# A change to a kernel

A Trainium2 kernel in raw Bass. Each change is traced through the code before it is run; then its result is given, and at the end why.

## The inputs

From the reference program:

~~~python
kernel_name = 'mk_conv_attn_hybrid_d2_conv_nchw128_r4_3943ef'
~~~

The reference program's inputs, by name, type and shape:

~~~text
x: float32 [16, 32, 16, 16]
L0_conv_weight_comp: float32 [32, 169]
L0_conv_kpe: float32 [1, 1, 51, 51]
L1_attn_Wq: float32 [32, 32]
L1_attn_bq: float32 [32]
L1_attn_Wk: float32 [32, 32]
L1_attn_bk: float32 [32]
L1_attn_Wv: float32 [32, 32]
L1_attn_bv: float32 [32]
L1_attn_Wo: float32 [32, 32]
L1_attn_bo: float32 [32]
L1_attn_Ws: float32 [32, 1]
L1_attn_bs: float32 [1]
L1_ffn_ffn_w1: float32 [33, 19, 32, 128]
L1_ffn_ffn_b1: float32 [33, 19, 128]
L1_ffn_ffn_w2: float32 [33, 19, 128, 32]
L1_ffn_ffn_b2: float32 [33, 19, 32]
L1_ffn_wq: float32 [33, 19, 32, 32]
L1_ffn_wk: float32 [33, 19, 32, 32]
L1_ffn_wv: float32 [33, 19, 32, 32]
L1_ffn_wo: float32 [33, 19, 32, 32]
L1_ffn_attn_mask: bool [33, 19]
L1_ffn_ffn_mask: bool [33, 19]
~~~

## The kernel

This version passes the check below. Parts that the changes do not touch are left out, as marked.

~~~python
import numpy as np
import concourse.bass as bass
from concourse import mybir
from contextlib import ExitStack
F32 = mybir.dt.float32
BF16 = mybir.dt.bfloat16
I32 = mybir.dt.int32
U32 = mybir.dt.uint32
U8 = mybir.dt.uint8
U16 = mybir.dt.uint16
ALU = mybir.AluOpType
ACT = mybir.ActivationFunctionType
AX = mybir.AxisListType
P = 128
B, C, HW = 16, 32, 16
S = HW * HW
NH = S // P
NG = B * C // P
GB = B // NG
KS = 51
R = KS // 2
YH = P // HW
# ... lines 23 to 29 left out
NOPS, NSTEPS, HID = 19, 33, 128
SCALE = float(np.float32(1.0 / np.sqrt(C)))
DECAY = float(np.exp(np.float32(-0.1)))
NEG = -1e30
# ... lines 34 to 46 left out
def constants():
    ident = np.eye(P, dtype=np.float32)
# ... lines 49 to 55 left out
    rows = np.arange(P)
# ... lines 57 to 59 left out
    rank = np.tile(NOPS - np.arange(NOPS, dtype=np.float32), (P, 1))
    c = {"constf": np.concatenate([blk.reshape(P, -1), col.reshape(P, -1), same.astype(np.float32), stepcode, rank], axis=1)}
    i = np.arange(S)[:, None]
    j = np.arange(S)[None, :]
# ... lines 64 to 71 stand in the diff
            chunk[k, q, k, q] = 1
    gather = np.repeat(chunk.transpose(1, 0, 2, 3), C, axis=0)
    c["gather"] = gather.reshape(P, NV * C)
    c["chosen"] = np.repeat(np.repeat(np.eye(NV, dtype=np.float32), GB, axis=0), C, axis=1)
# ... lines 76 to 78 left out
def build(nc, d):
    with ExitStack() as ctx:
        def sb(name, shape, dt=F32):
            return ctx.enter_context(nc.sbuf_tensor(name, shape, dt))
        def sem(name):
            return ctx.enter_context(nc.semaphore(name))
        constf = sb("constf", [P, NG * C + NG * B + P + NSTEPS + NOPS])
        ident = sb("ident", [P, P])[:, :]
# ... lines 87 to 94 left out
        stepcode = part(constf, NSTEPS)[0:NOPS, :]
# ... lines 96 to 107 stand in the diff
        xcc = sb("xcc", [P, C, NH, B])
# ... lines 109 to 124 left out
        dev = sb("dev", [P, NH * B])
# ... lines 126 to 131 stand in the diff
        sqT = sb("sqT", [P, NG, S])
# ... lines 133 to 138 left out
        hT = sb("hT", [P, NG, S])
        outT = sb("outT", [P, NG, S])
        qT = sb("qT", [P, NG, S])
        v = sb("v", [P, NH, B, C])
# ... lines 143 to 157 stand in the diff
        wl2 = sb("wl2", [C, GB * C + C + 1])
# ... lines 159 to 173 left out
        dmax = sb("dmax", [1, 1])
# ... lines 175 to 181 stand in the diff
        code = sb("code", [NOPS, NSTEPS])
# ... lines 183 to 187 left out
        top = sb("top", [1, 1])
# ... lines 189 to 204 stand in the diff
        s_gather, s_chosen, s_spread = sem("gather_loaded"), sem("chosen_loaded"), sem("spread_loaded")
        s_tabi, s_tabmove = sem("step_table_ready"), sem("step_table_moved")
        s_wA, s_wF, s_out = sem("step_attn_weights_loaded"), sem("step_ffn_weights_loaded"), sem("out_stored")
        s_dve = sem("dve_chain")
        s_zero = sem("pool_constants_written")
        s_filtD, s_filtP = sem("filter_rows_by_dve"), sem("filter_rows_by_pool")
        s_toep, s_toepA, s_toepD = sem("toeplitz_in_psum"), sem("toeplitz_copied_by_act"), sem("toeplitz_copied_by_dve")
        s_mean, s_xc, s_sq, s_vh, s_vhs, s_vp, s_std, s_rstd = (sem(n) for n in (
            "mean_in_psum", "x_centred", "x_squared", "half_vars_in_psum", "half_vars_copied", "vars_in_psum",
            "deviation_ready", "rstd_ready"))
        s_conv, s_convA, s_convD = sem("conv_in_psum"), sem("conv_scaled_by_act"), sem("conv_scaled_by_dve")
        s_lnc, s_lns, s_lnv, s_lnd, s_ln = (sem(n) for n in (
            "half_centred", "half_squared", "variance_ready", "ln_deviation_ready", "half_normed"))
        s_bd, s_bdv, s_spk, s_negm, s_vb = (sem(n) for n in (
            "block_weights_ready", "value_weights_ready", "spikes_ready", "mask_ready", "v_bias_added"))
        s_cen, s_rc, s_rq, s_rv, s_rd, s_ri1, s_ri2, s_ri3, s_rb, s_hlo, s_hhi, s_row0 = (sem(n) for n in (
            "centring_matrix_ready", "group_centred_in_psum", "group_squared", "group_variance_in_psum", "group_deviation_ready",
# ... lines 222 to 237 stand in the diff
                return
# ... lines 239 to 249 stand in the diff
        CBANK = (2, 2, 3, 3, 2, 3, 0, 1)
        CDRAIN = "AADDADAD"
        TOKENS = (4, 6)
# ... lines 253 to 256 left out
        CONVT = "DD"
# ... lines 258 to 266 stand in the diff
        K_PRE = K_WVO + 2
        K_CUR = K_PRE + NH
        K_Q = K_CUR + 1
        K_V = K_Q + 2 * NG
        K_CNT = K_V + NG
        K_RES = K_CNT + 1
        K_ATT = K_RES + NH
        STATIC = CONVT + PRE + RESY
        assert K_ATT + NG == len(STATIC)
        LATT = LPRE + ATTY
# ... lines 277 to 295 stand in the diff
                    n = count(who, self.owners[:k - RING + 1])
                    wait(pe, s_da if who == "A" else s_dd, self.a if who == "A" else self.d, n)
                elif k == 0:
                    wait(pe, s_da, self.a, 0)
                    wait(pe, s_dd, self.d, 0)
            def filled(self, eng, k):
                wait(eng, s_task, self.at, k + 1)
            def drained(self, eng, k):
                wait(eng, s_da, self.a, count("A", self.owners[:k]))
                wait(eng, s_dd, self.d, count("D", self.owners[:k]))
        st = Tasks(STATIC, y0=K_ATT)
        def rep(ap, n):
            p, m = ap.shape
            return ap.unsqueeze(1).broadcast_to([p, n, m])
        def flat(ap):
            names = "abcd"[:len(ap.shape) - 1]
            return ap.rearrange(f"p {' '.join(names)} -> p ({' '.join(names)})")
# ... lines 313 to 335 left out
        def _(sp):
            sp.dma_start(ident, d["identf"]).then_inc(s_id, 16)
            sp.dma_start(flat(wx[:, 0:1, :, :]), d["wx"][:, 0:NQ * HW]).then_inc(s_wx0, 16)
            sp.dma_start(flat(wx[:, 1:, :, :]), d["wx"][:, NQ * HW:]).then_inc(s_wx, 16)
# ... lines 340 to 344 left out
            sp.dma_start(flat(xin[:, :, :, :]).rearrange("p (h n) -> p h n", h=NH),
# ... lines 346 to 352 stand in the diff
            sp.wait_ge(s_tabi, 1)
# ... lines 354 to 358 left out
            reg_code, reg_op, reg_step, reg_kind, reg_r = (
# ... lines 360 to 386 left out
            for i in range(2):
                sp.wait_ge(s_fin, 2 * i + 1)
# ... lines 389 to 415 stand in the diff
            nc.gpsimd.memset(eps[:, :], 1e-5).then_inc(s_zero, 1)
            nc.gpsimd.memset(onesb[:, :], 1.0).then_inc(s_zero, 1)
# ... lines 418 to 429 stand in the diff
            for g in range(NG):
                wait(pool, s_da, 0, count("A", STATIC[:K_V + g + 1]))
# ... lines 432 to 446 stand in the diff
                pool.alloc_register("pool_" + n) for n in ("code", "op", "step", "kind", "round"))
            pool.reg_mov(reg_r, 1)
# ... lines 449 to 456 left out
                placed(nc.gpsimd, g).then_inc(s_ri3, 1)
# ... lines 458 to 469 stand in the diff
                pool.reg_alu(reg_kind, reg_code, 3, ALU.bitwise_and)
                b = pool.snap(reg_step, min_val=0, max_val=NSTEPS - 1)
# ... lines 472 to 479 stand in the diff
            pe.matmul(t.bank(k)[:, 0:cols], lhsT, rhs, start=True, stop=True).then_inc(s_task, 1)
        def transposed_pe(pe, k, src, h):
            st.fill_wait(pe, k)
            for g in range(NG):
                mm = pe.transpose(st.bank(k)[:, g * P:(g + 1) * P], flat(src[:, h, g * GB:(g + 1) * GB, :]), ident)
            mm.then_inc(s_task, 1)
        def strip(b):
            q = b % GB
# ... lines 488 to 572 stand in the diff
                for h in range(NH + 1):
                    if h:
                        pe.wait_ge(s_lnc, NH * n + h)
                    spare(SPAREB, SPARE)
            def spare(into, n):
                for i in range(n):
                    pe.matmul(into, ident[:, 0:P // 2].bitcast(BF16), constf[:, 0:2 * P].bitcast(BF16), start=True, stop=True)
            pe.wait_ge(s_zero, 1)
            for i in range(WARM):
                pe.matmul(bank[0][:, 0:2 * P], ones256[:, 0:P // 2].bitcast(BF16), ones256[:, :].bitcast(BF16), start=True, stop=True)
            def toeplitz(ck):
                for i in range(NT):
# ... lines 585 to 590 left out
                    if TBANK[n] in TBANK[:n]:
                        last = max(m for m in range(n) if TBANK[m] == TBANK[n])
# ... lines 593 to 665 left out
            for g in range(NG):
                mm = pe.matmul(st.bank(K_CUR)[0:B, 0:S], wsb[:, g, :], xt[:, g, :], start=(g == 0), stop=(g == NG - 1))
# ... lines 668 to 676 left out
            reg_att, reg_task, reg_da, reg_dd = (pe.alloc_register(n) for n in ("pe_att", "pe_task", "pe_da", "pe_dd"))
# ... lines 678 to 683 left out
            pe.reg_mov(reg_dd, count("D", STATIC))
            reg_code, reg_op, reg_step, reg_kind, reg_r = (
                pe.alloc_register("pe_" + n) for n in ("code", "op", "step", "kind", "round"))
            pe.reg_mov(reg_r, 1)
# ... lines 688 to 712 stand in the diff
                else:
                    pe.wait_ge(s_resD, g - 1)
                pe.matmul(bank[CENTREB[g]][:, 0:S], centre[:, :], outT[:, g, :], start=True, stop=True).then_inc(s_rc, 1)
            def variance(g):
                pe.wait_ge(s_rq, g + 1)
                for k in range(NV):
                    mm = pe.matmul(bank[VARB[g]][0:C, 0:C], gather[:, k, :], sqT[:, g, k * C:(k + 1) * C],
                                   start=(k == 0), stop=(k == NV - 1))
                mm.then_inc(s_rv, 1)
            def scale(g):
                if g == NG - 1:
                    pe.wait_ge(s_ri2, 1)
                else:
# ... lines 726 to 732 stand in the diff
# ... lines 733 to 740 left out
            scale(0)
            scale(1)
            variance(2)
# ... lines 744 to 750 stand in the diff
                with pe.If(pe.snap(reg_next) != 0):
                    pe.reg_alu(reg_loads, reg_r, 16, ALU.mult)
                    loads = pe.snap(reg_loads)
                    pe.wait_ge(s_wA, loads)
                    for i in range(2):
                        pe.matmul(bank[into[i]][:, 0:P], wa[:, i * GB * C:(i + 1) * GB * C],
                                  rep(wa[:, (2 * GB + i) * C:(2 * GB + i + 1) * C], NG), start=True, stop=True).then_inc(s_wp, 1)
            weight_products(FIRSTP)
            with pe.While(lambda: pe.snap(reg_code) < NONE):
# ... lines 760 to 815 left out
                with pe.If(kind >= 2):
                    att = pe.snap(reg_att)
                    t = Tasks(LATT, pe.snap(reg_task), pe.snap(reg_da), pe.snap(reg_dd))
                    wp = pe.snap(reg_wp)
                    wait(pe, s_bd2, wp, 2)
                    pe.wait_ge(s_hlo, 2)
                    pe.wait_ge(s_hhi, 2)
                    def ahead():
# ... lines 824 to 843 stand in the diff
                    token0_row()
                    weigh_pe(pe, att, t, len(LPRE), NG - 1)
                    k = K_HF + GB + 1
                    t.drained(pe, k - 1)
                    outputs(t, k, (0, 1))
                    t.drained(pe, k)
# ... lines 850 to 855 left out
                with pe.If(kind == 2):
                    b = pe.snap(reg_step, min_val=0, max_val=NSTEPS - 1)
                    att = pe.snap(reg_att)
# ... lines 859 to 862 left out
                    pe.wait_ge(s_da, da)
                    pe.wait_ge(s_dd, dd)
# ... lines 865 to 887 stand in the diff
            def ln_act():
# ... lines 889 to 891 left out
                for h in range(NH):
                    hb = slice(h * B, (h + 1) * B)
                    act.wait_ge(s_lnv, h + 1)
                    nc.scalar.activation(dev[:, hb], var[:, hb], ACT.Sqrt, bias=eps[:, :], scale=1.0 / C).then_inc(s_lnd, 1)
# ... lines 896 to 901 left out
            def scale_conv(j):
                act.wait_ge(s_conv, j + 1)
                for cg in (2 * j, 2 * j + 1):
                    if CDRAIN[cg] == "A":
                        nc.scalar.activation(convr[:, cg, :], bank[CBANK[cg]][:, (cg % 2) * S:(cg % 2 + 1) * S], ACT.Copy,
                                             scale=rstd[:, cg:cg + 1]).then_inc(s_convA, 1)
# ... lines 908 to 946 left out
            def copy_values(t, k, g):
                t.filled(act, k)
                nc.scalar.activation(v[:, :, g * GB:(g + 1) * GB, :].rearrange("p h b c -> p h (b c)"),
                                     t.bank(k)[:, 0:S].rearrange("p (h n) -> p h n", h=NH), ACT.Copy).then_inc(s_da, 1)
# ... lines 951 to 988 left out
            with act.While(lambda: act.snap(reg_code) < NONE):
# ... lines 990 to 1021 left out
                r = act.snap(reg_r)
# ... lines 1023 to 1034 stand in the diff
                    t = Tasks(LATTF, act.snap(reg_task))
# ... lines 1036 to 1048 left out
        def _(dve):
            chain = {"base": 0, "n": 0}
            def link(ins):
                chain["n"] += 1
                ins.then_inc(s_dve, 1)
                dve.wait_ge(s_dve, chain["base"] + chain["n"])
# ... lines 1055 to 1163 left out
            with dve.If(dve.snap(reg_u) != 0):
                with dve.Fori(0, LIF_BLOCKS) as _i:
                    with dve.If(dve.snap(reg_u) != 0):
                        chain["base"], chain["n"] = dve.snap(reg_c), 0
# ... lines 1168 to 1170 left out
# ... lines 1171 to 1177 stand in the diff
            nc.vector.tensor_tensor(negm[:, :, :], maskc[:, :, :], rep(spm[:, :], NH), ALU.add).then_inc(s_negm, 1)
# ... lines 1179 to 1188 stand in the diff
                                                AX.X, ALU.max, negate=True)
# ... lines 1190 to 1211 stand in the diff
# ... lines 1212 to 1214 left out
            def normed(g):
                dve.wait_ge(s_rb, g + 1)
                nc.vector.tensor_tensor(hT[:, g, :], bank[VARB[g]][:, S:2 * S], hT[:, g, :],
                                        ALU.mult).then_inc(s_hlo if g < 2 else s_hhi, 1)
# ... lines 1219 to 1227 left out
            reg_code, reg_op, reg_step, reg_kind, reg_r = (
# ... lines 1229 to 1243 left out
            reg_att, reg_task, reg_da, reg_dd = (dve.alloc_register(n) for n in ("dve_att", "dve_task", "dve_da", "dve_dd"))
            dve.reg_alu(reg_c, reg_c, chain["n"], ALU.add)
            dve.reg_mov(reg_att, B)
            reg_wp, reg_ffa, reg_ffd = (dve.alloc_register("dve_" + n) for n in ("weight_products", "ffn_act", "ffn_dve"))
            dve.reg_mov(reg_wp, 0)
            dve.reg_mov(reg_ffa, count("A", STATIC))
            dve.reg_mov(reg_ffd, count("D", STATIC))
            dve.reg_mov(reg_task, len(STATIC))
            dve.reg_mov(reg_da, count("A", STATIC))
# ... lines 1253 to 1275 stand in the diff
                    wp = dve.snap(reg_wp)
                    for i, (diagonal, scale) in enumerate(((bda, SCALE), (bdv, 1.0))):
                        dve.wait_ge(s_wp, wp + (i + 1))
                        block_diagonal(diagonal, bank[of[i]][:, 0:P], scale).then_inc(s_bd2, 1)
# ... lines 1280 to 1289 left out
            with dve.While(lambda: dve.snap(reg_code) < NONE):
# ... lines 1291 to 1338 left out
                with dve.If(kind >= 2):
                    att = dve.snap(reg_att)
                    chain["base"], chain["n"] = dve.snap(reg_c), 0
# ... lines 1342 to 1348 stand in the diff
                    b = dve.snap(reg_step, min_val=0, max_val=NSTEPS - 1)
                    chain["base"], chain["n"] = dve.snap(reg_c), 0
# ... lines 1351 to 1353 left out
                    normed_output(t, K_HF + GB, NG - 1, hT).then_inc(s_dd, 1)
# ... lines 1355 to 1377 left out
def kernel(**inputs):
# ... lines 1379 to 1385 left out
    def swapped(a):
        return _np.swapaxes(a, -1, -2)
    def tok(a):
        return a.reshape(B, C, S).transpose(2, 0, 1).reshape(S, B * C)
    def down(a):
        return _np.tile(a.reshape(1, -1), (P, 1))
    def reps(a):
        return _np.tile(a.reshape(C, -1), (GB, 1))
# ... lines 1394 to 1398 left out
    ff = {n: g["L1_ffn_" + n].reshape((steps,) + g["L1_ffn_" + n].shape[2:])
          for n in ("wq", "wk", "wv", "wo", "ffn_w1", "ffn_b1", "ffn_w2", "ffn_b2")}
    arrays = {
        "xtok": tok(g["x"]), "xrev": tok(g["x"][:, :, :, ::-1]),
        "wx": wc[:, :, columns].reshape(NCK, C8, NQ, HW, HW).transpose(3, 1, 0, 2, 4).reshape(P, NCK * NQ * HW),
        "kx": _np.repeat(kper[R - HW + 1:R + HW, R - HW + 1 + shifts].transpose(1, 0, 2), C8, axis=0).reshape(P, NB * HW),
        "wl1": _np.concatenate([reps(at["Wq"]), reps(at["Wk"]), reps(at["Ws"]), reps(at["bq"]),
# ... lines 1406 to 1413 stand in the diff
# ... lines 1414 to 1422 left out
~~~

## The check

Each version is built for the chip and then run in the instruction-level simulator with its race detector on. The run must end, and the outputs must be finite and agree with the reference within bounds. A version can fail by a data race, a semaphore race, a deadlock, NaN or inf, wrong values, a read of memory that it has not written, or a refusal by the build. The simulator fills memory that was never written with NaN and refuses most reads of bytes that still belong to an earlier tile.

## Change 1, to the kernel above

~~~diff
--- before.py
+++ after.py
@@ -64,8 +64,6 @@
     ok = ((j <= i) & (j >= i - 32)) | (j % 16 == 0) | (j < 4)
     m = np.where(ok, 0.0, NEG).astype(np.float32).reshape(NH, P, S).transpose(1, 0, 2)
     c["maskc"] = np.ascontiguousarray(m).reshape(P, NH * S)
-    mt = np.where(ok.T, 0.0, NEG).astype(np.float32).reshape(NH, P, S).transpose(1, 0, 2)
-    c["maskt"] = np.ascontiguousarray(mt).reshape(P, NH * S)
     chunk = np.zeros((NV, GB, NV, GB), np.float32)
     for k in range(NV):
         for q in range(GB):
@@ -96,12 +94,10 @@
         rank = part(constf, NOPS)[0:1, :]
         ones256 = sb("ones256", [P, P])
         onesb = sb("onesb", [B, P], BF16)
-        identb = sb("identb", [P, P], BF16)
-        onesq = sb("onesq", [P, P], BF16)
+        onesq = sb("onesq", [1, P], BF16)
         onesc = sb("onesc", [P, C])
         tiny = sb("tiny", [1, S], BF16)
         maskc = sb("maskc", [P, NH, S])
-        maskt = sb("maskt", [P, NH, S])
         eps = sb("eps", [P, 1])
         xin = sb("xin", [P, NH, B, C])
         xrev = sb("xrev", [P, NH, B, C])
@@ -126,6 +122,7 @@
         inv = sb("inv", [P, NH * B])
         table = sb("table", [1, 1])
         seen = sb("seen", [1, 1])
+        loaded = sb("loaded", [1, 1])
         xt = sb("xt", [P, NG, S])
         kt = sb("kt", [P, NG, S])
         centre = sb("centre", [P, P])
@@ -143,15 +140,12 @@
         relu = big[:, 0:GB * NG * S].rearrange("p (q g s) -> p q g s", q=GB, g=NG)
         probT = [big[:, (GB * NG + NH * i) * S:(GB * NG + NH * (i + 1)) * S].rearrange("p (h s) -> p h s", h=NH)
                  for i in range(B)]
-        halves = sb("halves", [P, B - GB, S])
+        NSH = 6
+        sh = [sb(f"shifted{i}", [P, NH, S]) for i in range(NSH)]
         nmax = sb("nmax", [P, B, NH])
-        rest = sb("rest", [P, B, NH])
-        parts = sb("parts", [P, NH, B, C], BF16)
-        mrow = sb("mrow", [P, NG, S], BF16)
         sinv = sb("sinv", [P, NG, S])
         yn = sb("yn", [P, NG, S])
         negm = sb("negm", [P, NH, S])
-        negmT = sb("negmT", [P, NH, S], BF16)
         wl1 = sb("wl1", [P, 2 * C + 5])
         wqr, wkr = wl1[:, 0:C], wl1[:, C:2 * C]
         wsr, bqr, bkr, bsr, bor = (wl1[:, 2 * C + i:2 * C + i + 1] for i in range(5))
@@ -175,7 +169,6 @@
         unsettled = sb("unsettled", [1, 1], I32)
         spk = sb("spk", [B, S], BF16)
         spm = sb("spm", [P, S])
-        spmT = sb("spmT", [P, NH])
         masks8 = sb("masks8", [NOPS, 2, NSTEPS], U8)
         maskf = sb("maskf", [NOPS, 2, NSTEPS])
         anyf = sb("anyf", [NOPS, NSTEPS])
@@ -189,16 +182,15 @@
         hit = sb("hit", [1, NOPS])
         opi = sb("opi", [1, 1], I32)
         NWA = 2 * GB * C + 2 * C
-        wa = sb("wa", [C, NWA + HID])
-        wf = sb("wf", [HID, C + 2])
-        w1r = sb("w1r", [P, HID])
-        wfs = sb("wfs", [HID, C + 2])
+        wa = sb("wa", [C, NWA])
+        wf = sb("wf", [P, C + 2 + HID])
+        wfs = sb("wfs", [P, C + 2 + HID])
+        w1r = wfs[:, C + 2:]
         h0 = sb("h0", [HID, 1])
         w2s, b1s, b2s = wfs[:, 0:C], wfs[:, C:C + 1], wfs[:, C + 1:C + 2]
         tabd = nc.dram_tensor("step_table", [NOPS, NSTEPS + 1], I32)
         psum = ctx.enter_context(nc.psum_tensor("bank", [P, 8 * 512], F32))
         bank = [psum[:, i * 512:(i + 1) * 512] for i in range(8)]
-        s_maskt = sem("transposed_mask_loaded")
         s_xrev, s_xin, s_id, s_cf, s_mask, s_wx0, s_wx, s_kx, s_wl1, s_wl2, s_tabl = (sem(n) for n in (
             "reversed_x_loaded", "x_loaded", "identity_loaded", "constf_loaded", "mask_loaded", "first_filter_weights_loaded", "filter_weights_loaded", "kpe_loaded",
             "attn_weights_loaded", "attn_value_weights_loaded", "step_masks_loaded"))
@@ -222,16 +214,14 @@
             "group_deviation_inverted", "last_group_scale_placed", "group_scale_placed", "group_scale_in_psum",
             "first_groups_normed", "last_groups_normed", "first_token0_in_psum"))
         s_task, s_da, s_dd = sem("task_in_psum"), sem("task_drained_by_act"), sem("task_drained_by_dve")
-        s_S, s_nm, s_hi, s_mid, s_part, s_M, s_mr, s_T, s_P, s_ps = (sem(n) for n in (
-            "scores_in_psum", "row_max_ready", "max_high_parts", "max_middle_parts", "max_parts_ready", "max_rows_in_psum",
-            "max_rows_copied", "shifted_scores_in_psum", "exponentials_ready", "halves_added"))
-        s_negmT, s_resP, s_resD, s_idb = (sem(n) for n in (
-            "transposed_mask_ready", "residual_added_by_pool", "residual_added_by_dve", "bf16_identity_ready"))
+        s_S, s_nm, s_cp, s_sh, s_T, s_P = (sem(n) for n in (
+            "scores_in_psum", "row_max_ready", "scores_copied", "scores_shifted", "shiftedT_in_psum", "exponentials_ready"))
+        s_resP, s_resD = sem("residual_added_by_pool"), sem("residual_added_by_dve")
         s_w1z, s_row, s_op, s_seen, s_wp, s_bd2 = sem("ffn_weights_placed"), sem("token0_in_psum"), sem("op_ready"), sem("op_seen_by_pool"), sem(
             "step_weight_products_in_psum"), sem("step_block_weights_ready")
         s_h0, s_h0r, s_rowc = sem("token0_hidden_in_psum"), sem("token0_hidden_ready"), sem("token0_copied")
         s_fin = sem("out_ready")
-        s_w1p = sem("first_ffn_rows_placed")
+        s_seen2 = sem("loads_seen_by_pool")
         block = ctx.enter_context(nc.Block())
         def wait(eng, s, base, k):
             if type(base) is int and base + k <= 0:
@@ -239,11 +229,7 @@
             eng.wait_ge(s, base + k)
         RING = 2
         NPAIR = B // 2
-        LAG = 3
-        FIRST = 2 * LAG
-        SBANK = [b if b < FIRST else b % 3 for b in range(B)]
-        TBANKS = [3 + b % 3 for b in range(B)]
-        YBANK, MBANK = 6, 7
+        YBANKS = (6, 7)
         NT = NE // 4
         TBANK = [(0, 1, 5, 7, 6)[n % 5] for n in range(3 * NT)] + [(0, 1, 5, 7)[n % 4] for n in range(NT)]
         STATS = 4
@@ -258,9 +244,9 @@
         PRE = "A" + "A" + "AD" + "A" + "AAAA" + "AAAA" + "AAAA" + "D" + "AA"
         ATTY = "DDDD"
         RESY = "DDDD"
-        CENTREB = (1, 4, 7, 6)
-        VARB = (0, 2, 5, 3)
-        LPRE = "AAAA" + "AAAA"
+        CENTREB = (1, 2, 3, 6)
+        VARB = (0, 4, 5, 7)
+        LPRE = "AAAA" + "ADAD"
         FF = "ADAD" + "ADAD" + "AAAD"
         K_CONVT = 0
         K_WVO = K_CONVT + len(CONVT)
@@ -277,19 +263,19 @@
         SPARE = 7
         LATTF = LPRE + ATTY[:NG - 1] + "ADAD" + ATTY[-1] + "AA" + "ADAD" + "AD"
         K_HF = len(LPRE) + NG - 1
-        HBANK = ((0, 1, 2, 7), (3, 5, 6, 4))
+        HBANK = ((0, 1, 2, 3), (6, 5, 7, 4))
         TOKEN0 = bank[4]
         FIRST0 = bank[0]
-        ZBANK = (0, 1, 2, 7)
-        PBANK = (3, 5)
-        FIRSTP = (6, 7)
+        ZBANK = (0, 1, 2, 3)
+        PBANK = (4, 5)
+        FIRSTP = (1, 2)
         def count(who, owners):
             return sum(o == who for o in owners)
         class Tasks:
             def __init__(self, owners, at=0, a=0, d=0, y0=len(LPRE)):
                 self.owners, self.at, self.a, self.d, self.y0 = owners, at, a, d, y0
             def bank(self, k):
-                return bank[YBANK if k >= self.y0 else 8 - RING + k % RING]
+                return bank[YBANKS[(k - self.y0) % 2] if k >= self.y0 else 8 - RING + k % RING]
             def fill_wait(self, pe, k):
                 if k >= RING:
                     who = self.owners[k - RING]
@@ -346,7 +332,6 @@
                          d["xtok"].rearrange("(h p) n -> p h n", p=P)).then_inc(s_xin, 16)
             sp.dma_start(masks8[:, :, :], d["masks"]).then_inc(s_tabl, 16)
             sp.dma_start(flat(maskc[:, :, :]), d["maskc"]).then_inc(s_mask, 16)
-            sp.dma_start(flat(maskt[:, :, :]), d["maskt"]).then_inc(s_maskt, 16)
             sp.dma_start(flat(gather[:, :, :]), d["gather"]).then_inc(s_gather, 16)
             sp.dma_start(flat(chosen[:, :, :]), d["chosen"]).then_inc(s_chosen, 16)
             sp.dma_start(spread[:, :], d["spread"]).then_inc(s_spread, 16)
@@ -389,27 +374,20 @@
                 sp.dma_start(d["out"].rearrange("(g p) s -> p g s", p=P)[:, 2 * i:2 * i + 2, :],
                              outT[:, 2 * i:2 * i + 2, :]).then_inc(s_out, 16)
             sp.wait_ge(s_out, 32)
-        def attention_pool(pool, base, masked):
-            for n in range(NPAIR + 2):
-                if n < NPAIR:
-                    bs = slice(2 * n, 2 * n + 2)
-                    top2 = nmax[:, bs, :].rearrange("p b h -> p h b")
-                    rest2 = rest[:, bs, :].rearrange("p b h -> p h b")
-                    wait(pool, s_nm, base, 2 * n + 2)
-                    nc.gpsimd.tensor_copy(parts[:, :, bs, 0], top2).then_inc(s_hi, 2)
-                    wait(pool, s_hi, base, 2 * n + 2)
-                    nc.gpsimd.tensor_tensor(rest2, top2, parts[:, :, bs, 0], ALU.subtract)
-                    nc.gpsimd.tensor_tensor(parts[:, :, bs, 1], top2, parts[:, :, bs, 0], ALU.subtract).then_inc(s_mid, 2)
-                    wait(pool, s_mid, base, 2 * n + 2)
-                    nc.gpsimd.tensor_tensor(parts[:, :, bs, 2], rest2, parts[:, :, bs, 1], ALU.subtract).then_inc(s_part, 2)
-                if n >= LAG + 1:
-                    for b in (2 * (n - LAG - 1), 2 * (n - LAG - 1) + 1):
-                        if b < B - GB:
-                            wait(pool, s_P, base, b + 1)
-                            nc.gpsimd.tensor_tensor(halves[:, b, :], probT[b][:, 0, :], probT[b][:, 1, :],
-                                                    ALU.add).then_inc(s_ps, 1 if b < B - GB - 1 else 1 + GB)
-                if masked and n >= NPAIR:
-                    masked(n - NPAIR)
+        def attention_pool(pool, masked, between, reg_att=None):
+            for b in range(B):
+                if masked:
+                    pool.wait_ge(s_nm, b + 1)
+                else:
+                    att = pool.snap(reg_att) + 1
+                    pool.wait_ge(s_nm, att)
+                    pool.wait_ge(s_cp, att)
+                    pool.reg_alu(reg_att, reg_att, 1, ALU.add)
+                for ih in range(NH):
+                    last = nc.gpsimd.tensor_scalar(sh[b % NSH][:, ih, :], sh[b % NSH][:, ih, :], nmax[:, b, ih:ih + 1], 1.0,
+                                                   ALU.subtract if masked else ALU.add, ALU.mult)
+                last.then_inc(s_sh, 1)
+                between(b)
         @block.gpsimd
         def _(pool):
             nc.gpsimd.memset(ones256[:, :], 1.0 / S).then_inc(s_zero, 1)
@@ -418,12 +396,10 @@
             nc.gpsimd.memset(dsum[:, :], 0.0).then_inc(s_zero, 1)
             nc.gpsimd.memset(onesq[:, :], 1.0)
             nc.gpsimd.memset(onesc[:, :], 1.0)
-            nc.gpsimd.memset(tiny[:, :], 1e-30)
-            nc.gpsimd.memset(parts[:, :, :, :], 0.0).then_inc(s_zero, 1)
+            nc.gpsimd.memset(tiny[:, :], 1e-30).then_inc(s_zero, 1)
             for ck in (1, 2, 3):
                 filter_rows(ck, pool, nc.gpsimd.tensor_tensor, s_filtP)
             pool.wait_ge(s_id, 16)
-            nc.gpsimd.tensor_copy(identb[:, :], ident).then_inc(s_idb, 1)
             wait(pool, s_da, 0, count("A", STATIC[:K_PRE]))
             pool.wait_ge(s_cf, 16)
             nc.gpsimd.tensor_tensor(bdv[:, :], wvo[:, :], blk, ALU.mult).then_inc(s_bdv, 1)
@@ -432,15 +408,14 @@
                 for h in range(NH):
                     vg = v[:, h, g * GB:(g + 1) * GB, :]
                     nc.gpsimd.tensor_tensor(vg, vg, rep(bvo[:, :], GB), ALU.add).then_inc(s_vb, 1)
-            pool.wait_ge(s_maskt, 16)
-            wait(pool, s_dd, 0, count("D", STATIC[:K_CNT + 1]))
-            for h in range(NH):
-                nc.gpsimd.tensor_scalar(negmT[:, h, :], maskt[:, h, :], spmT[:, h:h + 1], None, ALU.add).then_inc(s_negmT, 1)
             def residual(g):
                 wait(pool, s_dd, 0, count("D", STATIC[:K_ATT + g + 1]))
                 wait(pool, s_da, 0, count("A", STATIC[:K_ATT]))
                 nc.gpsimd.tensor_tensor(outT[:, g, :], outT[:, g, :], yn[:, g, :], ALU.add).then_inc(s_resP, 1)
-            attention_pool(pool, 0, residual)
+            def residuals(b):
+                if b >= 12 and (b - 12) % 3 == 0:
+                    residual((b - 12) // 3)
+            attention_pool(pool, True, residuals)
             reg_att = pool.alloc_register("pool_att")
             pool.reg_mov(reg_att, B)
             reg_code, reg_op, reg_step, reg_kind, reg_r = (
@@ -458,12 +433,8 @@
             reg_next = pool.alloc_register("pool_next_kind")
             pool.reg_alu(reg_next, reg_code, 3, ALU.bitwise_and)
             with pool.If(pool.snap(reg_next) == 1):
-                pool.wait_ge(s_wA, 16)
                 pool.wait_ge(s_wF, 16)
                 pool.wait_ge(s_ri3, NG - 1)
-                for q in range(GB):
-                    nc.gpsimd.tensor_copy(w1r[q * C:(q + 1) * C, :], wa[:, NWA:NWA + HID]).then_inc(s_w1p, 1)
-                pool.wait_ge(s_w1p, GB)
                 nc.gpsimd.tensor_copy(wfs[:, :], wf[:, :]).then_inc(s_w1z, 1)
             with pool.While(lambda: pool.snap(reg_code) < NONE):
                 pool.reg_alu(reg_step, reg_code, 2, ALU.logical_shift_right)
@@ -472,8 +443,13 @@
                 kind = pool.snap(reg_kind)
                 nc.gpsimd.memset(seen[:, :], 0.0).then_inc(s_seen, 1)
                 with pool.If(kind >= 2):
-                    attention_pool(pool, pool.snap(reg_att), None)
-                    pool.reg_alu(reg_att, reg_att, B, ALU.add)
+                    def place_weights(b):
+                        if b == 10:
+                            r = pool.snap(reg_r)
+                            pool.wait_ge(s_wF, r * 16)
+                            nc.gpsimd.tensor_tensor(loaded[:, :], eps[0:1, :], eps[0:1, :], ALU.add).then_inc(s_seen2, 1)
+                            nc.gpsimd.tensor_copy(wfs[:, :], wf[:, :]).then_inc(s_w1z, 1)
+                    attention_pool(pool, False, place_weights, reg_att)
                 next_step(pool, b, reg_r, reg_op, reg_code)
         def product_pe(pe, t, k, lhsT, rhs, cols):
             t.fill_wait(pe, k)
@@ -488,85 +464,53 @@
             return b // GB, slice(q * C, (q + 1) * C), (q * C, 0)
         def score_pe(pe, b, h, keys):
             g, rows, at_row = strip(b)
-            mm = pe.matmul(bank[SBANK[b]][:, h * S:(h + 1) * S], qT[rows, g, h * P:(h + 1) * P], keys[rows, g, :],
+            mm = pe.matmul(bank[b % 4][:, h * S:(h + 1) * S], qT[rows, g, h * P:(h + 1) * P], keys[rows, g, :],
                            start=True, stop=True, tile_position=at_row)
             if h == NH - 1:
                 mm.then_inc(s_S, 1)
-        def shifted_pe(pe, b, h, keys):
-            g, rows, at_row = strip(b)
-            mm = pe.matmul(bank[TBANKS[b]][:, h * S:(h + 1) * S], keys[rows, g, h * P:(h + 1) * P], qT[rows, g, :],
-                           start=False, stop=(h == NH - 1), tile_position=at_row)
-            if h == NH - 1:
-                mm.then_inc(s_T, 1)
-        def max_rows_pe(pe, base, n):
-            wait(pe, s_part, base, 2 * n + 2)
-            to = slice(2 * C * (n % 2), 2 * C * (n % 2 + 1))
-            if n >= 2:
-                wait(pe, s_mr, base, 2 * n - 2)
+        def scores_pe(pe, bs, keys):
             for h in range(NH):
-                mm = pe.matmul(bank[MBANK][to, h * P:(h + 1) * P], flat(parts[:, h, 2 * n:2 * n + 2, :]), identb[:, :],
-                               start=True, stop=True, tile_position=(0, 2 * C * (n % 2)))
-            mm.then_inc(s_M, 2)
-        def shift_pe(pe, base, n, masked):
-            wait(pe, s_mr, base, 2 * n + 2)
-            for b in (2 * n, 2 * n + 1):
-                if b >= FIRST - 3:
-                    wait(pe, s_P, base, b - 2)
-                else:
-                    wait(pe, s_nm, base, b + 4)
-                g, rows, at_row = strip(b)
-                if masked:
-                    pe.matmul(bank[TBANKS[b]][:, :], identb[:, :], flat(negmT[:, :, :]), start=True, stop=False)
-                pe.matmul(bank[TBANKS[b]][:, :].rearrange("p (h s) -> p h s", h=NH), onesq[rows, :], rep(mrow[rows, g, :], NH),
-                          start=not masked, stop=False, tile_position=at_row)
+                for b in bs:
+                    score_pe(pe, b, h, keys)
+        def turn_pe(pe, base, b):
+            wait(pe, s_sh, base, b + 1)
+            if b >= 2:
+                wait(pe, s_P, base, b - 1)
+            for jh in range(NH):
+                for ih in range(NH):
+                    mm = pe.transpose(bank[4 + b % 2][:, jh * S + ih * P:jh * S + (ih + 1) * P],
+                                      sh[b % NSH][:, ih, jh * P:(jh + 1) * P], ident)
+            mm.then_inc(s_T, 1)
         def weigh_pe(pe, base, t, k0, g):
-            t.drained(pe, k0 + g)
+            t.drained(pe, k0 + max(g - 1, 0))
             if t is st and g == 0:
                 pe.wait_ge(s_vb, NG * NH)
             wait(pe, s_P, base, GB * (g + 1))
-            out = bank[YBANK]
+            out = bank[YBANKS[g % 2]]
             for jh in range(NH):
                 for q in range(GB):
                     b = g * GB + q
                     pe.matmul(out[q * C:(q + 1) * C, 0:S], v[:, jh, b, :], probT[b][:, jh, :],
                               start=(jh == 0), stop=(jh == NH - 1), tile_position=(0, q * C))
             if t is st:
-                pe.matmul(out[:, S:2 * S], onesq[0:1, :], tiny[:, :], start=True, stop=False)
-            if g < NG - 1:
-                wait(pe, s_ps, base, GB * (g + 1) if g < NG - 2 else B)
+                pe.matmul(out[:, S:2 * S], onesq[:, :], tiny[:, :], start=True, stop=False)
+            for jh in range(NH):
                 for q in range(GB):
-                    mm = pe.matmul(out[q * C:(q + 1) * C, S:2 * S], onesc[:, :], halves[:, g * GB + q, :],
-                                   start=t is not st, stop=True, tile_position=(0, q * C))
-            else:
-                for jh in range(NH):
-                    for q in range(GB):
-                        mm = pe.matmul(out[q * C:(q + 1) * C, S:2 * S], onesc[:, :], probT[g * GB + q][:, jh, :],
-                                       start=t is not st and jh == 0, stop=(jh == NH - 1), tile_position=(0, q * C))
+                    mm = pe.matmul(out[q * C:(q + 1) * C, S:2 * S], onesc[:, :], probT[g * GB + q][:, jh, :],
+                                   start=t is not st and jh == 0, stop=(jh == NH - 1), tile_position=(0, q * C))
             mm.then_inc(s_task, 1)
-        def first_scores_pe(pe, bs, keys):
-            for h in range(NH):
-                for b in bs:
-                    score_pe(pe, b, h, keys)
-        def attention_pe(pe, base, t, k0, keys, ahead, masked=None):
+        def attention_pe(pe, base, t, k0, keys, ahead, masked):
             ahead()
-            t.drained(pe, k0)
-            max_rows_pe(pe, base, 0)
-            for n in range(LAG, NPAIR + LAG):
-                if n - LAG + 1 < NPAIR:
-                    max_rows_pe(pe, base, n - LAG + 1)
-                shift_pe(pe, base, n - LAG, masked)
-                if n < NPAIR:
-                    wait(pe, s_nm, base, 2 * n - 1 if n > LAG else 2)
-                for h in range(NH):
-                    for i in range(2):
-                        if n < NPAIR:
-                            score_pe(pe, 2 * n + i, h, keys)
-                    for i in range(2):
-                        shifted_pe(pe, 2 * (n - LAG) + i, h, keys)
-                if n >= LAG + 2 and n % 2 == 1 and n < NPAIR + LAG - 1:
-                    weigh_pe(pe, base, t, k0, (n - LAG - 2) // 2)
-                if masked and n == NPAIR + 1:
-                    masked()
+            for n in range(B // 2):
+                if n + 2 < B // 2:
+                    wait(pe, s_nm, base, 2 * n + 2)
+                    if not masked:
+                        wait(pe, s_cp, base, 2 * n + 2)
+                    scores_pe(pe, (2 * n + 4, 2 * n + 5), keys)
+                turn_pe(pe, base, 2 * n)
+                if n % 2 == 0 and n:
+                    weigh_pe(pe, base, t, k0, n // 2 - 1)
+                turn_pe(pe, base, 2 * n + 1)
         @block.tensor
         def _(pe):
             def keep_clock(n):
@@ -688,25 +632,20 @@
             reg_next, reg_loads = pe.alloc_register("pe_next_kind"), pe.alloc_register("pe_attn_loads")
             pe.wait_ge(s_tabmove, 32)
             def before_spikes():
-                first_scores_pe(pe, (0, 1, 2, 3), kt)
+                scores_pe(pe, (0, 1, 2, 3), kt)
                 pe.wait_ge(s_spk, 1)
                 st.fill_wait(pe, K_CNT)
-                pe.matmul(st.bank(K_CNT)[:, 0:S], onesb[:, :], spk[:, :], start=True, stop=True)
-                for h in range(NH):
-                    mm = pe.matmul(st.bank(K_CNT)[:, S + h:S + h + 1], spk[:, h * P:(h + 1) * P], onesb[:, 0:1], start=True, stop=True)
-                mm.then_inc(s_task, 1)
+                pe.matmul(st.bank(K_CNT)[:, 0:S], onesb[:, :], spk[:, :], start=True, stop=True).then_inc(s_task, 1)
                 for h in range(NH):
                     transposed_pe(pe, K_RES + h, tok, h)
                 spare(bank[5], 6)
-                first_scores_pe(pe, (4, 5), kt)
-                pe.wait_ge(s_idb, 1)
-                pe.wait_ge(s_negmT, NH)
             def first_token0():
                 pe.wait_ge(s_resP, 1)
                 pe.wait_ge(s_cen, 1)
                 pe.wait_ge(s_nm, B)
                 pe.matmul(FIRST0[0:1, C:2 * C], outT[:, 0, 0:1], centre[:, 0:C], start=True, stop=True).then_inc(s_row0, 1)
-            attention_pe(pe, 0, st, K_ATT, kt, before_spikes, first_token0)
+            attention_pe(pe, 0, st, K_ATT, kt, before_spikes, True)
+            first_token0()
             def centred(g):
                 if g < 2:
                     pe.wait_ge(s_resP, g + 1)
@@ -726,7 +665,6 @@
                     pe.wait_ge(s_ri3, g + 1)
                 pe.matmul(bank[VARB[g]][:, S:2 * S], spread[:, :], invs[:, g, :], start=True, stop=True).then_inc(s_rb, 1)
             centred(0)
-            pe.wait_ge(s_P, B - 2)
             centred(1)
             weigh_pe(pe, 0, st, K_ATT, NG - 1)
             pe.wait_ge(s_op, 1)
@@ -744,7 +682,7 @@
             centred(3)
             scale(2)
             variance(3)
-            spare(TOKEN0, 4)
+            spare(bank[1], 4)
             scale(3)
             def weight_products(into=PBANK):
                 pe.reg_alu(reg_next, reg_code, 2, ALU.bitwise_and)
@@ -824,20 +762,18 @@
                         product_pe(pe, t, 0, bda[:, :], hT[:, 0, :], S)
                         product_pe(pe, t, 1, bda[:, :], hT[:, 1, :], S)
                         t.drained(pe, 1)
-                        first_scores_pe(pe, (0, 1, 2, 3), hT)
+                        scores_pe(pe, (0, 1, 2, 3), hT)
                         product_pe(pe, t, 2, bda[:, :], hT[:, 2, :], S)
                         product_pe(pe, t, 3, bda[:, :], hT[:, 3, :], S)
-                        t.drained(pe, 2)
-                        first_scores_pe(pe, (4, 5), hT)
                         for g in range(NG):
                             values(t, NG + g, hT, g, bdv[:, :])
-                    attention_pe(pe, att, t, len(LPRE), hT, ahead)
+                    attention_pe(pe, att, t, len(LPRE), hT, ahead, False)
                 with pe.If(kind == 3):
                     b = pe.snap(reg_step, min_val=0, max_val=NSTEPS - 1)
                     t = Tasks(LATTF, pe.snap(reg_task), pe.snap(reg_da), pe.snap(reg_dd))
                     att = pe.snap(reg_att)
                     pe.wait_ge(s_w1z, r)
-                    wait(pe, s_P, att, B - 2)
+                    wait(pe, s_P, att, B - 1)
                     t.drained(pe, K_HF - 1)
                     token0(r)
                     hidden(r, 0)
@@ -865,23 +801,29 @@
                     pe.matmul(TOKEN0[0:1, C:2 * C], hT[:, 0, 0:1], ident[:, 0:C], start=True, stop=True).then_inc(s_row, 1)
                     next_step(pe, b, reg_r, reg_op, reg_code)
                     weight_products()
-        def attention_act(act, base, masked):
+        def attention_act(act, base, masked, meanwhile=()):
             if masked:
                 for h in range(NH):
                     st.filled(act, K_RES + h)
                     nc.scalar.activation(outT[:, :, h * P:(h + 1) * P], st.bank(K_RES + h)[:, :].rearrange("p (g s) -> p g s", g=NG),
                                          ACT.Identity, bias=bor).then_inc(s_da, 1)
-            def copy_rows(n):
-                wait(act, s_M, base, 2 * n + 2)
-                to = slice(2 * C * (n % 2), 2 * C * (n % 2 + 1))
-                nc.scalar.activation(mrow[to, n // 2, :], bank[MBANK][to, 0:S], ACT.Copy).then_inc(s_mr, 2)
-            copy_rows(0)
-            for n in range(NPAIR):
-                if n + 1 < NPAIR:
-                    copy_rows(n + 1)
-                for b in (2 * n, 2 * n + 1):
-                    wait(act, s_T, base, b + 1)
-                    nc.scalar.activation(flat(probT[b]), bank[TBANKS[b]][:, :], ACT.Exp).then_inc(s_P, 1)
+            def copy_scores(b):
+                wait(act, s_S, base, b + 1)
+                if b >= NSH:
+                    wait(act, s_T, base, b - NSH + 1)
+                nc.scalar.activation(flat(sh[b % NSH]), bank[b % 4][:, :], ACT.Copy).then_inc(s_cp, 1)
+            if not masked:
+                for b in range(4):
+                    copy_scores(b)
+                    if b < len(meanwhile):
+                        meanwhile[b]()
+                for m in meanwhile[4:]:
+                    m()
+            for b in range(B):
+                if not masked and b + 4 < B:
+                    copy_scores(b + 4)
+                wait(act, s_T, base, b + 1)
+                nc.scalar.activation(flat(probT[b]), bank[4 + b % 2][:, :], ACT.Exp, scale=-1.0 if masked else 1.0).then_inc(s_P, 1)
         @block.scalar
         def _(act):
             act.dma_start(flat(kx[:, :, :]), d["kx"]).then_inc(s_kx, 16)
@@ -1023,12 +965,13 @@
                 with act.If(kind >= 2):
                     att = act.snap(reg_att)
                     t = Tasks(LATT, act.snap(reg_task))
-                    for g in range(NG):
+                    def queries(g):
                         t.filled(act, g)
                         nc.scalar.activation(qT[:, g, :], t.bank(g)[:, 0:S], ACT.Copy).then_inc(s_da, 1)
-                    for g in range(NG):
-                        copy_values(t, NG + g, g)
-                    attention_act(act, att, False)
+                    queries(0)
+                    queries(1)
+                    attention_act(act, att, False, (lambda: queries(2), lambda: queries(3),
+                                                    lambda: copy_values(t, NG, 0), lambda: copy_values(t, NG + 2, 2)))
                     act.reg_alu(reg_att, reg_att, B, ALU.add)
                 with act.If(kind == 3):
                     b = act.snap(reg_step, min_val=0, max_val=NSTEPS - 1)
@@ -1171,7 +1114,6 @@
             chain["base"], chain["n"] = dve.snap(reg_c), 0
             nc.vector.tensor_scalar(spk[:, :], mem[:, :], 1.0, None, ALU.is_ge).then_inc(s_spk, 1)
             st.filled(dve, K_CNT)
-            nc.vector.tensor_scalar(spmT[:, :], st.bank(K_CNT)[:, S:S + NH], 0.5, NEG, ALU.is_lt, ALU.mult)
             nc.vector.tensor_scalar(spm[:, :], st.bank(K_CNT)[:, 0:S], 0.5, NEG, ALU.is_lt, ALU.mult).then_inc(s_dd, 1)
             dve.wait_ge(s_mask, 16)
             wait(dve, s_dd, 0, count("D", STATIC[:K_CNT + 1]))
@@ -1179,10 +1121,12 @@
             dve.wait_ge(s_negm, 1)
             def row_max(base, b, masked):
                 wait(dve, s_S, base, b + 1)
-                scores = bank[SBANK[b]]
+                scores = bank[b % 4]
                 if masked:
+                    if b >= NSH:
+                        wait(dve, s_T, base, b - NSH + 1)
                     for ih in range(NH):
-                        m = nc.vector.tensor_tensor_reduce(probT[b][:, ih, :], scores[:, ih * S:(ih + 1) * S],
+                        m = nc.vector.tensor_tensor_reduce(sh[b % NSH][:, ih, :], scores[:, ih * S:(ih + 1) * S],
                                                            negm[:, ih, :], -1.0, -FLOOR, ALU.add, ALU.min, nmax[:, b, ih:ih + 1])
                 else:
                     m = nc.vector.tensor_reduce(nmax[:, b, :], scores.rearrange("p (h j) -> p h j", h=NH),
@@ -1190,22 +1134,22 @@
                 m.then_inc(s_nm, 1)
             def normed_output(t, k, g, to):
                 t.filled(dve, k)
-                link(nc.vector.reciprocal(sinv[:, g, :], bank[YBANK][:, S:2 * S]))
-                return nc.vector.tensor_tensor(to[:, g, :], bank[YBANK][:, 0:S], sinv[:, g, :], ALU.mult)
+                link(nc.vector.reciprocal(sinv[:, g, :], bank[YBANKS[g % 2]][:, S:2 * S]))
+                return nc.vector.tensor_tensor(to[:, g, :], bank[YBANKS[g % 2]][:, 0:S], sinv[:, g, :], ALU.mult)
             def masked_output(g):
                 normed_output(st, K_ATT + g, g, yn).then_inc(s_dd, 1)
                 if g >= 2:
                     wait(dve, s_dd, 0, count("D", STATIC[:K_ATT + g + 1]))
                     wait(dve, s_da, 0, count("A", STATIC[:K_ATT]))
                     nc.vector.tensor_tensor(outT[:, g, :], outT[:, g, :], yn[:, g, :], ALU.add).then_inc(s_resD, 1)
-            def attention_dve(base, masked, output, late=None):
+            def attention_dve(base, masked, output, early=()):
                 for b in range(B):
                     row_max(base, b, masked)
-                    if b == B - 3:
-                        output(0)
-                    if late and b >= B - 2 - GB and b < B - 2:
-                        late(b - (B - 2 - GB))
-                output(1)
+                    if b == 3:
+                        for e in early:
+                            e()
+                    if b in (10, 14):
+                        output((b - 10) // GB)
             def inverted(g):
                 dve.wait_ge(s_rd, g + 1)
                 nc.vector.reciprocal(invg[:, g, :], devg[:, g, :]).then_inc(s_ri1, 1)
@@ -1253,23 +1197,15 @@
             dve.reg_mov(reg_dd, count("D", STATIC))
             dve.reg_mov(reg_r, 1)
             reg_next = dve.alloc_register("dve_next_kind")
-            def place_weights(q, r):
-                rows = slice(q * C, (q + 1) * C)
-                if q == 0:
-                    ffa, ffd = dve.snap(reg_ffa), dve.snap(reg_ffd)
-                    dve.wait_ge(s_da, ffa)
-                    dve.wait_ge(s_dd, ffd)
-                    dve.wait_ge(s_wA, r * 16)
-                    dve.wait_ge(s_wF, r * 16)
-                nc.vector.tensor_copy(w1r[rows, :], wa[:, NWA:NWA + HID])
-                if q == GB - 1:
-                    nc.vector.tensor_copy(wfs[:, :], wf[:, :]).then_inc(s_w1z, 1)
             def place_next():
                 dve.reg_alu(reg_next, reg_code, 3, ALU.bitwise_and)
                 with dve.If(dve.snap(reg_next) == 1):
                     r = dve.snap(reg_r)
-                    for q in range(GB):
-                        place_weights(q, r)
+                    ffa, ffd = dve.snap(reg_ffa), dve.snap(reg_ffd)
+                    dve.wait_ge(s_da, ffa)
+                    dve.wait_ge(s_dd, ffd)
+                    dve.wait_ge(s_wF, r * 16)
+                    nc.vector.tensor_copy(wfs[:, :], wf[:, :]).then_inc(s_w1z, 1)
             def weight_diagonals(of=PBANK):
                 dve.reg_alu(reg_next, reg_code, 2, ALU.bitwise_and)
                 with dve.If(dve.snap(reg_next) != 0):
@@ -1342,7 +1278,11 @@
                     t = Tasks(LATT, dve.snap(reg_task))
                     def output(g):
                         normed_output(t, len(LPRE) + g, g, hT).then_inc(s_dd, 1)
-                    attention_dve(att, False, output, lambda q: place_weights(q, r))
+                    def copy_values(g):
+                        t.filled(dve, NG + g)
+                        nc.vector.tensor_copy(v[:, :, g * GB:(g + 1) * GB, :].rearrange("p h b c -> p h (b c)"),
+                                              t.bank(NG + g)[:, 0:S].rearrange("p (h n) -> p h n", h=NH)).then_inc(s_dd, 1)
+                    attention_dve(att, False, output, (lambda: copy_values(1), lambda: copy_values(3)))
                     output(2)
                     dve.reg_alu(reg_c, reg_c, chain["n"], ALU.add)
                 with dve.If(kind == 3):
@@ -1406,8 +1346,9 @@
                                 reps(at["bk"]), down(at["bs"]), reps(at["bo"])], axis=1),
         "wl2": _np.concatenate([_np.tile(at["Wv"].T, (1, GB)), at["Wo"], at["bv"].reshape(C, 1)], axis=1),
         "wa": _np.concatenate([_np.tile(swapped(ff["wq"]), (1, 1, GB)), _np.tile(swapped(ff["wv"]), (1, 1, GB)),
-                               swapped(ff["wk"]), ff["wo"], ff["ffn_w1"]], axis=2),
-        "wf": _np.concatenate([ff["ffn_w2"], ff["ffn_b1"][:, :, None], _np.tile(ff["ffn_b2"], (1, GB))[:, :, None]], axis=2),
+                               swapped(ff["wk"]), ff["wo"]], axis=2),
+        "wf": _np.concatenate([ff["ffn_w2"], ff["ffn_b1"][:, :, None], _np.tile(ff["ffn_b2"], (1, GB))[:, :, None],
+                               _np.tile(ff["ffn_w1"], (1, GB, 1))], axis=2),
         "masks": _np.stack([g["L1_ffn_attn_mask"].T[:, ::-1], g["L1_ffn_ffn_mask"].T[:, ::-1]], axis=1),
     }
     arrays.update(consts)
~~~

### Trace

1. Hunks in order.
- Constants: `maskt` is dropped from the arrays.
- Buffers: `identb` and `maskt` go, `onesq` shrinks to `[1, P]`, `loaded [1,1]` is added. `halves`, `rest`, `parts`, `mrow`, `negmT`, `spmT` go. `sh`, six tiles `[P, NH, S]`, is added.
- Weights: `wa` loses the HID columns, `wf`/`wfs` become `[P, C+2+HID]`, and `w1r` is a view of `wfs`.
- Semaphores: `s_maskt`, `s_hi`, `s_mid`, `s_part`, `s_M`, `s_mr`, `s_ps`, `s_negmT`, `s_idb`, `s_w1p` go. `s_cp`, `s_sh`, `s_seen2` are new.
- Banks: `YBANKS=(6,7)`, new `CENTREB`, `VARB`, `HBANK`, `ZBANK`, `PBANK=(4,5)`, `FIRSTP=(1,2)`. LPRE becomes "AAAA"+"ADAD".
- SP: one load fewer.
- Pool: `attention_pool` shifts score rows in place, and `place_weights` runs at b = 10.
- PE: `scores_pe`, `turn_pe`, and `weigh_pe` over two banks.
- ACT: `copy_scores`, and `Exp` with scale -1 or 1.
- DVE: masked `row_max` writes `sh`. Two value copies move here.
- Host: `wa` and `wf` are repacked.

2. Arithmetic of the masked path. `tensor_tensor_reduce(sh[b % NSH][:, ih, :], scores..., negm..., -1.0, -FLOOR, ALU.add, ALU.min, nmax...)` leaves -(s+m) in `sh` and the minimum, -max, in `nmax`. Pool subtracts and gets max-(s+m). `Exp` with `scale=-1.0` gives exp(s+m-max). In the unmasked path `negate=True` gives -max, Pool adds it, and the scale is 1.0. Both signs agree.

3. Ring of `sh` with NSH = 6. Masked trip b = 6 writes `sh[0]` after `wait(dve, s_T, base, 1)`, so after `turn_pe(0)` has read it. Trip 15 writes `sh[3]` after s_T >= 10, the turn of b = 9. ACT's `copy_scores` uses the same distance. In the first unmasked step `copy_scores(0)` writes `sh[0]`, last used by b = 12. PE turned b = 12 long before the new scores, and s_S orders the copy after them. No overlap.

4. Score banks `b % 4`. PE at n = 0 issues scores 4 and 5 into banks 0 and 1 after s_nm >= 2; at n = 5 scores 14 and 15 go to banks 2 and 3 after s_nm >= 12. In the masked path only DVE reads these banks, so s_nm suffices. Unmasked, ACT also reads them and s_cp is added to the wait. Could ACT and DVE read one score bank together in the unmasked path? Both `copy_scores(b)` and `row_max` wait for `s_S >= base+b+1`, neither for the other, and read `bank[b % 4]` whole. The Trainium skill's PSUM page says ScalarE-read with VectorE-read on one bank and quadrant raises `PSUM_COLLISION`. No printed line orders those two reads. This is a possible conflict, dependent on whether the check counts two reads.

5. Turn banks 4 and 5. `turn_pe(b)` for b >= 2 waits `s_P >= base + b - 1`, which is the exponential of b-2 reading the same bank. Trip 15 waits for 14 exponentials, covering b = 13. That closes reuse.

6. `weigh_pe` banks. g = 2 uses bank 6 and waits `drained(k0+1)`, which covers task k0+0, the former user. g = 3 uses bank 7 and waits `drained(k0+2)`, covering k0+1. `normed_output` reads `YBANKS[g%2]`; in LATTF the last output is k = 15, and (15-8)%2 = 1 gives bank 7, the same.

7. Now the counts of the new semaphores across the first, masked attention. s_nm: `m.then_inc(s_nm, 1)` fires in both branches, so 16 after the masked pass. s_sh: `last.then_inc(s_sh, 1)` in both, 16. s_T: 16. s_P: 16. s_S: 16.

8. s_cp: its only increment is in `copy_scores`, `...ACT.Copy).then_inc(s_cp, 1)`. Calls stand under `if not masked:` and `if not masked and b + 4 < B:`. During the masked pass nothing is added, so s_cp = 0. Could an unseen line add to it? The name is introduced by this change, and every unseen line is common to both versions, so none can name it.

9. First unmasked step. Pool has `pool.reg_mov(reg_att, B)`, so reg_att = 16. At b = 0, `att = pool.snap(reg_att) + 1` = 17, then `pool.wait_ge(s_nm, att)`, met by DVE's row_max(0), then `pool.wait_ge(s_cp, att)` needs 17.

10. ACT in the same step: the loop `for b in range(4): copy_scores(b)` raises s_cp to 4. Then at b = 0 it calls `copy_scores(4)`, which waits `s_S >= base + 5`. PE issued only scores 0 to 3 in `ahead()`. Its n = 0 trip needs s_nm >= base+2 and `wait(pe, s_cp, base, 2 * n + 2)`. PE's initial `reg_att` stands among left-out lines, but its s_P and s_nm waits with the same base need 16. So PE wants s_cp >= 18 and stops.

11. Result: s_cp stays at 4. PE issues neither scores 4 and 5 nor `turn_pe(0)`, ACT waits for s_S = base+5, Pool waits for s_cp = 17. Even without PE's wait on s_cp, a full unmasked pass adds only 16 copies, and Pool's first wait of 17 precedes any new s_sh, hence any turn. `copy_scores(6)` wants s_T >= base+1. Pool alone closes the cycle.

12. Does such a step occur? The step kinds come from input masks and the computed op. `with pool.If(kind >= 2)` is entered for any step with the attention bit. The mask values are not printed; with 33 steps and 19 ops, a run with no such step is improbable.

13. Remaining places. `place_weights` at b = 10 waits `s_wF >= r*16` and follows scores built from the finished previous step, so the old readers of `wfs` are behind it. `loaded` reads `eps`, written by the memset in the pool preamble; s_seen2 has no waiter, which harms nothing. `spare(bank[1], 4)` follows variance(3); the readers of the centred banks are left out. `PBANK` shares bank 4 with TOKEN0; the reader's wait in `next_step` is left out.

14. Weighing. The simultaneous bank reads of step 4 are possible from the first unmasked scores onward, though both are reads. The s_cp shortfall of 16 holds on every schedule, once any attention step is reached. The forecast is a hang: Pool, PE and ACT wait on one another in the first unmasked attention.

Verdict before the run: it deadlocks (chance of passing: 5 in 100).

### Result

The version failed with a data race.

~~~text
PsumBankConflict: PSUM bank conflict (core 0): Activation READ(bank) and the earlier DVE READ(bank) both use PSUM bank 0, partitions 0-31, and nothing orders them: the earlier instruction is DVE instruction #189 and engine Activation is only synchronized with DVE instructions through #188.
Prior Instruction I-2893 : DVE TensorReduce wait:S[scores_in_psum]>=R[DVE_tmp_2890] out=[dt.float32@nmax_set:[[32, 128], [1, 2]]] in=[dt.float32@bank_set:[[4096, 128], [256, 2], [1, 256]]] op=AluOpType.max axis=AxisListType.X negate=True  update:S[row_max_ready]++1
Current Instruction I-2042 : ACT Activation wait:S[scores_in_psum]>=R[Activation_tmp_2039] out=[dt.float32@shifted0_set:[[512, 128], [1, 512]]] in=[dt.float32@bank_set:[[4096, 128], [1, 512]], 0, 1, 0] func=ActivationFunctionType.Copy  update:S[scores_copied]++1
~~~

## Trying a fix

Step 4 found this conflict: `copy_scores(b)` and `row_max` both wait on `scores_in_psum`, neither on the other; ACT's Copy and DVE instruction #189 read bank 0 unordered. An ACT wait on `s_nm` orders them. Steps 8 to 11 found the hidden hang: `s_cp` lacks the masked pass's 16; `row_max` can supply them.

~~~diff
--- before.py
+++ after.py
@@ -810,4 +810,5 @@
             def copy_scores(b):
                 wait(act, s_S, base, b + 1)
+                wait(act, s_nm, base, b + 1)
                 if b >= NSH:
                     wait(act, s_T, base, b - NSH + 1)
@@ -1129,4 +1130,6 @@
                         m = nc.vector.tensor_tensor_reduce(sh[b % NSH][:, ih, :], scores[:, ih * S:(ih + 1) * S],
                                                            negm[:, ih, :], -1.0, -FLOOR, ALU.add, ALU.min, nmax[:, b, ih:ih + 1])
+                        if ih == 0:
+                            m.then_inc(s_cp, 1)
                 else:
                     m = nc.vector.tensor_reduce(nmax[:, b, :], scores.rearrange("p (h j) -> p h j", h=NH),
~~~

The `s_nm` wait puts each ACT read after the DVE read of the same scores, and PE refills a bank only after both counts. DVE waits for no later copy before `row_max(b)`, so no cycle appears. The masked pass leaves `s_cp` at 16, matching Pool's 17 and PE's 18. ACT's first increment follows DVE's sixteen through `s_nm`. The main risk is a later fault in the FFN banks or `s_w1z`, whose neighbours are partly left out. Chance of passing: 66 in 100.

The patched version passed the check.

The pass confirms that the `s_nm` wait and the sixteen masked increments of `s_cp` suffice together; neither was tested alone, and the patched version was not run on a chip. The patch cures the fault: it gives up two engines reading one score bank at once. For `scores_pe(pe, (0, 1, 2, 3), hT)` in `ahead()`, which has no wait of its own on `s_nm` or `s_cp`, the order after the previous pass comes through the `s_sh` waits of the earlier `turn_pe` calls. The start values of `reg_att` on PE and ACT stand among left-out lines, so PE's 18 and the ACT base of 16 are inferred; those of Pool and DVE are printed.

## Why change 1 failed

The deciding rule is that two different engines may not use one PSUM bank and quadrant unordered, reads included, as the Trainium skill's PSUM page has it. Before the change DVE alone read the row-max scores from PSUM; ACT's `Exp` read `TBANKS`. A chip could be harmed: the page measured `PSUM_COLLISION` and wrong data for overlapping ScalarE and VectorE reads. Whether these two overlap is a matter of timing.

The trace in hindsight. Step 4 reached the pair, the equal waits and the page's rule, then left it as "a possible conflict, dependent on whether the check counts two reads". The cited page already says that reads against reads are included.

Step 14 then ranked it below the hang as "possible". A checker that asks for ordering needs no overlap in time, so the missing edge is certain. It is also met earlier: `copy_scores(0)` and `row_max` at b = 0 both run without any `s_cp` wait.

The counts in steps 8 to 11 hold, but that hang was not run. The patched version does not have it, because masked `row_max` now raises `s_cp` by 1 per trip. Step 12's doubt is settled by the message, since the unmasked copy executed.

To carry over. When a change adds a second engine that reads or writes a PSUM bank in the same quadrant, look for an order between the two accesses, by one wait or a chain of waits, not just from the producer to each. Rank a missing order above a hang when the unordered accesses can both run before the hang forms.
